# A change to a kernel

A Trainium2 kernel in raw Bass. Each change is traced through the code before it is run; then its result is given, and at the end why.

## The inputs

From the reference program:

~~~python
kernel_name = 'mk_dlrm_tower_d1_rec_r8_f29b60'
~~~

The reference program's inputs, by name, type and shape:

~~~text
r_dense_features: float32 [2048, 128]
ids: int32 [2048, 26]
tbl_0: float32 [1000, 128]
tbl_1: float32 [125000, 128]
tbl_2: float32 [12500, 128]
tbl_3: float32 [1250, 128]
tbl_4: float32 [12500, 128]
tbl_5: float32 [1000, 128]
tbl_6: float32 [1250, 128]
tbl_7: float32 [1000, 128]
tbl_8: float32 [1000, 128]
tbl_9: float32 [1000, 128]
tbl_10: float32 [12500, 128]
tbl_11: float32 [1000, 128]
tbl_12: float32 [1250, 128]
tbl_13: float32 [1250, 128]
tbl_14: float32 [1250, 128]
tbl_15: float32 [1000, 128]
tbl_16: float32 [1000, 128]
tbl_17: float32 [12500, 128]
tbl_18: float32 [1250, 128]
tbl_19: float32 [1250, 128]
tbl_20: float32 [1000, 128]
tbl_21: float32 [1000, 128]
tbl_22: float32 [1250, 128]
tbl_23: float32 [1000, 128]
tbl_24: float32 [1250, 128]
tbl_25: float32 [12500, 128]
W_top1: float32 [607, 512]
b_top1: float32 [512]
W_top2: float32 [512, 256]
b_top2: float32 [256]
W_top3: float32 [256, 1]
~~~

## The kernel

This version passes the check below.

~~~python
from contextlib import ExitStack
import numpy as np
import concourse.bass as bass
from concourse import mybir
F32 = mybir.dt.float32
F32R = mybir.dt.float32r
F16 = mybir.dt.float16
I32 = mybir.dt.int32
ALU = mybir.AluOpType
ACT = mybir.ActivationFunctionType
P = 128
TABLES = 26
N = TABLES + 1
B = 2048
HOT_ROWS = 1000
HOT = 9
ROWS = [1000, 125000, 12500, 1250, 12500, 1000, 1250, 1000, 1000, 1000, 12500, 1000, 1250, 1250, 1250, 1000, 1000,
        12500, 1250, 1250, 1000, 1000, 1250, 1000, 1250, 12500]
HOT_TABLES = [f for f in range(TABLES) if ROWS[f] == HOT_ROWS][:HOT]
GATHERED_TABLES = [f for f in range(TABLES) if f not in HOT_TABLES]
GATHERED = len(GATHERED_TABLES)
FEATURES = [0] + [1 + f for f in GATHERED_TABLES + HOT_TABLES]
HOT_FEATURE = 1 + GATHERED
HOT_P = 125
HOT_STEPS = HOT_ROWS // HOT_P
HOT_CUT = 112
TILE_COUNT = B // P
GROUP = 256
GROUPS = B // GROUP
TILES = GROUP // P
EMBED_SLOTS = 2 * TILES
SLOT_PLACES = N // HOT_STEPS
RAW_PLACES = TILES * SLOT_PLACES + 1
RING = 2
PAIR = 2
PAIR_ROWS = HOT * GROUPS // PAIR
HALF = N // 2
UNITS = HALF + 1
CHUNKS = 3
UNIT_P = UNITS * N // CHUNKS
H1, H2 = 512, 256
H1_CHUNKS, H2_CHUNKS = H1 // P, H2 // P
BLOCK = 4
TILE_BLOCKS = P // BLOCK
GROUP_BLOCKS = GROUP // BLOCK
ROUND_BLOCKS = 16
TILE_ROUNDS = TILE_BLOCKS // ROUND_BLOCKS
ROUNDS = TILES * TILE_ROUNDS
PER_BANK = 4
TILE_BANKS = -(-GATHERED // PER_BANK)
TRANSPOSE_USES = TILES * TILE_BANKS
EVEN_BANKS, ODD_BANKS = -(-TILE_BANKS // 2), TILE_BANKS // 2
SCRATCH = 4096
FIRST_IDS = 2 * TILES
MLP_USES = H1_CHUNKS + H2_CHUNKS + 1
STEPS = [
    "G0 S0 Q0 H0 M0 Q1 Q2 H1 G1 W0 Q3 H2 W1 M1 Q4 M2 W2 H3 W3 M3 D0".split(),
    "G0 Q0 H4 W4 M4 E0 Q1 Q2 H5 W5 G1 Q3 H6 M5 Q4 H7 H8 M6".split(),
]
LAST_STEPS = [
    "G0 S0 Q0 M0 Q1 G1 M1 M2 Q2 M3 D0 Q3 Q4".split(),
    "G0 M4 G1 M5 M6".split(),
]
FIRST_STEPS = "H0 Q0 H1 Q1 H2 H3 Q2 H4 H5 Q3 H6 H7 Q4 E0 H8".split()
def dlrm_tower(nc, dense_t, ids, hot_ids, row_numbers, tables, w1_dense, w1_again, w1_units, b1, w2, b2, w3, identity, late_rows, bounce, y):
    ctx = ExitStack()
    with ctx:
        def sb(name, shape, dtype):
            return ctx.enter_context(nc.sbuf_tensor(name, shape, dtype))
        def ps(name, shape):
            return ctx.enter_context(nc.psum_tensor(name, shape, F32))
        def sem(name):
            return ctx.enter_context(nc.semaphore(name))
        identity_sb = sb("identity_sb", [P, P], F32)
        late_sb = sb("late_sb", [P, HALF], I32)
        w1d_hi = sb("w1d_hi", [P, H1], F32R)
        w1d_lo = sb("w1d_lo", [P, H1], F32R)
        w1u_hi = sb("w1u_hi", [UNIT_P, CHUNKS, H1], F32R)
        w1u_lo = sb("w1u_lo", [UNIT_P, CHUNKS, H1], F32R)
        w2_hi = sb("w2_hi", [P, H1_CHUNKS, H2], F32R)
        w2_lo = sb("w2_lo", [P, H1_CHUNKS, H2], F32R)
        w3_sb = sb("w3_sb", [P, H2_CHUNKS], F32)
        b1_sb = sb("b1_sb", [P, H1_CHUNKS], F32)
        b2_sb = sb("b2_sb", [P, H2_CHUNKS], F32)
        ids_sb = sb("ids_sb", [P, TILE_COUNT, TABLES], I32)
        rows = sb("rows", [P, TILES, GATHERED, P], F32)
        dense_sb = sb("dense_sb", [P, 2, GROUP], F32)
        hot_ids_sb = sb("hot_ids_sb", [PAIR_ROWS, PAIR * GROUP], F16)
        selector = sb("selector", [PAIR_ROWS, PAIR_ROWS], F16)
        row_numbers_sb = sb("row_numbers_sb", [HOT_P, HOT_STEPS], F32)
        table_hi = sb("table_hi", [HOT_P, HOT, HOT_STEPS, P], F32R)
        table_lo = sb("table_lo", [HOT_P, HOT, HOT_STEPS, P], F32R)
        one_hot = sb("one_hot", [HOT_P, RING, HOT_STEPS, GROUP], F32R)
        embed_t = sb("embed_t", [P, EMBED_SLOTS, P, N], F32)
        units = sb("units", [P, 2, UNITS, GROUP_BLOCKS], F32)
        packed_hi = sb("packed_hi", [UNIT_P, BLOCK, CHUNKS, GROUP_BLOCKS], F32R)
        packed_lo = sb("packed_lo", [UNIT_P, BLOCK, CHUNKS, GROUP_BLOCKS], F32R)
        dense_hi = sb("dense_hi", [P, BLOCK, GROUP_BLOCKS], F32R)
        dense_lo = sb("dense_lo", [P, BLOCK, GROUP_BLOCKS], F32R)
        hidden1_hi = sb("hidden1_hi", [P, H1_CHUNKS, GROUP], F32R)
        hidden1_lo = sb("hidden1_lo", [P, H1_CHUNKS, GROUP], F32R)
        scratch = sb("scratch", [P, 4, GROUP], F32)
        hidden2_first = sb("hidden2_first", [P, GROUP], F32)
        y_sb = sb("y_sb", [1, 2, GROUP], F32)
        def by_chunk(at):
            return at.rearrange("p (s c q) -> p s c q", s=BLOCK, c=CHUNKS)
        packed_raw = by_chunk(scratch[0:UNIT_P, 0:CHUNKS, :].rearrange("p c b -> p (c b)"))
        hidden1_raw = scratch[:, 0:2, :]
        last_packed_raw = by_chunk(rows[0:UNIT_P, 0, 0:2 * CHUNKS, :].rearrange("p c d -> p (c d)"))
        hidden2 = [hidden2_first[:, :], scratch[:, CHUNKS, :]]
        spare = [embed_t[0:HOT_P, slot].rearrange("p b f -> p (b f)") for slot in range(TILES, EMBED_SLOTS)]
        places = [x[:, at * HOT_STEPS * P:(at + 1) * HOT_STEPS * P] for x in spare for at in range(SLOT_PLACES)]
        places.append(scratch[0:HOT_P, :, :].rearrange("p c b -> p (c b)"))
        raw_tables = [places[k % RAW_PLACES].rearrange("p (j d) -> p j d", d=P) for k in range(HOT)]
        landing = [scratch[:, 0:2, :].rearrange("p c b -> p (c b)"), scratch[:, 2:4, :].rearrange("p c b -> p (c b)"),
                   units[:, 1].rearrange("p k q -> p (k q)")[:, 0:H1]]
        w1d_sb, w1a_sb = landing[0], landing[1]
        transpose_ps = ps("transpose_ps", [P, 2, PER_BANK, P])
        gram_ps = ps("gram_ps", [P, 2, 512])
        hot_ids_ps = ps("hot_ids_ps", [P, 512])
        hot_ps = ps("hot_ps", [P, 512])
        mlp_ps = ps("mlp_ps", [P, 2, 512])
        weights_loaded = sem("weights_loaded")
        pieces_loaded = sem("pieces_loaded")
        const_loaded = sem("const_loaded")
        late_loaded = sem("late_loaded")
        ids_loaded = [sem("first_ids_loaded"), sem("other_ids_loaded")]
        gathered = [[sem(f"gathered{i}_{u}") for u in range(TILE_BANKS)] for i in range(TILES)]
        dense_loaded = sem("dense_loaded")
        dense_placed = sem("dense_placed")
        raw_loaded = [sem(f"raw_loaded{k}") for k in range(HOT)]
        hi_split = sem("hi_split")
        lo_split = sem("lo_split")
        hot_ids_loaded = sem("hot_ids_loaded")
        selector_ready = sem("selector_ready")
        hot_ids_ready = sem("hot_ids_ready")
        one_hot_ready = sem("one_hot_ready")
        hot_ready = sem("hot_ready")
        hot_copied = sem("hot_copied")
        banks_zeroed = sem("banks_zeroed")
        weights_hi = sem("weights_hi")
        weights_lo = sem("weights_lo")
        w1_summed = sem("w1_summed")
        transposed = sem("transposed")
        even_copied = sem("even_copied")
        odd_copied = sem("odd_copied")
        gram_ready = sem("gram_ready")
        late_copied = sem("late_copied")
        early_copied = sem("early_copied")
        units_stored = sem("units_stored")
        units_packed = sem("units_packed")
        dense_split_hi = sem("dense_split_hi")
        dense_split_lo = sem("dense_split_lo")
        last_units_hi = sem("last_units_hi")
        last_units_lo = sem("last_units_lo")
        units_hi = sem("units_hi")
        units_lo = sem("units_lo")
        hidden1_split = sem("hidden1_split")
        mlp_ready = sem("mlp_ready")
        mlp_copied = sem("mlp_copied")
        y_stored = [sem(f"y_stored{i}") for i in range(2)]
        pieces = [(landing[c][0:UNIT_P], w1u_hi[:, c, :], w1u_lo[:, c, :]) for c in range(CHUNKS)]
        pieces.append((scratch[:, :, :], w2_hi[:, :, :], w2_lo[:, :, :]))
        pieces.append((w1d_sb, w1d_hi[:, :], w1d_lo[:, :]))
        def features(u):
            return range(1 + u * GATHERED // TILE_BANKS, 1 + (u + 1) * GATHERED // TILE_BANKS)
        def embed_slot(g, t2):
            return (TILES * g + t2) % EMBED_SLOTS
        def over_group(g, f):
            first = embed_slot(g, 0)
            return embed_t[:, first:first + TILES, :, f]
        def dense_group(g):
            return dense_sb[:, g % 2, :]
        def dense_columns(g):
            return dense_group(g).rearrange("p (q s) -> p s q", s=BLOCK)
        def gram_slot(i, first, last):
            return gram_ps[:, i % 2, 0:ROUND_BLOCKS * N].rearrange("p (q m) -> p q m", m=N)[:, :, first:last]
        def hot_bank(n):
            return hot_ps[:, 0:GROUP] if n % 2 == 0 else mlp_ps[:, 1, 0:GROUP]
        def mlp_bank(g, m):
            if g == GROUPS - 1 and 2 <= m < H1_CHUNKS:
                return gram_ps[:, m % 2, 0:GROUP]
            return mlp_ps[:, m % 2, 0:GROUP]
        def bank_copies(tile, u):
            return tile * (EVEN_BANKS if u % 2 == 0 else ODD_BANKS) + u // 2 + 1
        def embed_source(t2, u):
            return transpose_ps[:, (t2 * TILE_BANKS + u) % 2, 0:len(features(u)), :]
        def embed_target(g, t2, u):
            f = features(u)
            return embed_t[:, embed_slot(g, t2), :, f[0]:f[-1] + 1].rearrange("p b n -> p n b")
        def unit_slot(buf, r, first, last):
            return units[:, buf, first:last, r * ROUND_BLOCKS:(r + 1) * ROUND_BLOCKS].rearrange("p k q -> p q k")
        block = ctx.enter_context(nc.Block())
        @block.sync
        def _(sp):
            def load_ids(part, tiles):
                sp.dma_start(ids_sb[:, tiles, :], ids[:, tiles, :]).then_inc(ids_loaded[part], 16)
            def load_dense(g):
                if g >= 2:
                    sp.wait_ge(dense_placed, g - 1)
                    sp.wait_ge(dense_split_lo, g - 1)
                sp.dma_start(dense_group(g), dense_t[:, g * GROUP:(g + 1) * GROUP]).then_inc(dense_loaded, 16)
            def load_hot_table(k):
                if k >= RAW_PLACES:
                    sp.wait_ge(lo_split, k - RAW_PLACES + 1)
                for p in (slice(0, HOT_CUT), slice(HOT_CUT, HOT_P)):
                    sp.dma_start(raw_tables[k][p],
                                 tables[HOT_TABLES[k]].rearrange("(p j) d -> p j d", p=HOT_P)[p]).then_inc(raw_loaded[k], 16)
            def pack(g, buf, landing):
                sp.wait_ge(early_copied, ROUNDS * (g + 1))
                sp.dma_start(bounce, units[:, buf].rearrange("p k q -> p (k q)")).then_inc(units_stored, 16)
                sp.wait_ge(units_stored, 16 * (g + 1))
                by_row = bounce.rearrange("(s n) x -> s (n x)", s=BLOCK)[:, 0:N * UNITS * GROUP_BLOCKS]
                sp.dma_start(landing.rearrange("p s c q -> p s (c q)"),
                             by_row.rearrange("s (p x) -> p s x", p=UNIT_P)).then_inc(units_packed, 16)
            def store_y(g):
                sp.wait_ge(mlp_copied, MLP_USES * (g + 1) + 1)
                sp.dma_start(y[g * GROUP:(g + 1) * GROUP, :].rearrange("b c -> c b"), y_sb[:, g % 2, :]).then_inc(y_stored[g % 2], 16)
            load_ids(0, slice(0, FIRST_IDS))
            sp.dma_start(identity_sb[:, :], identity).then_inc(const_loaded, 16)
            sp.dma_start(row_numbers_sb[:, :], row_numbers).then_inc(const_loaded, 16)
            load_hot_table(0)
            load_hot_table(1)
            load_ids(1, slice(FIRST_IDS, TILE_COUNT))
            load_dense(0)
            sp.dma_start(late_sb[:, :], late_rows).then_inc(late_loaded, 16)
            for k in range(2, min(HOT, RAW_PLACES)):
                load_hot_table(k)
            sp.dma_start(b1_sb[:, :], b1).then_inc(weights_loaded, 16)
            sp.dma_start(b2_sb[:, :], b2).then_inc(weights_loaded, 16)
            sp.dma_start(w3_sb[:, :], w3).then_inc(weights_loaded, 16)
            for k in range(RAW_PLACES, HOT):
                load_hot_table(k)
            load_dense(1)
            sp.wait_ge(lo_split, HOT)
            for c in range(CHUNKS):
                sp.dma_start(pieces[c][0], w1_units.rearrange("(p c) h -> c p h", c=CHUNKS)[c]).then_inc(pieces_loaded, 16)
            sp.wait_ge(weights_lo, CHUNKS)
            sp.dma_start(scratch[:, :, :], w2.rearrange("(c p) h -> p c h", p=P)).then_inc(weights_loaded, 16)
            sp.wait_ge(weights_lo, CHUNKS + 1)
            sp.dma_start(w1d_sb, w1_dense).then_inc(weights_loaded, 16)
            sp.dma_start(w1a_sb, w1_again).then_inc(weights_loaded, 16)
            sp.wait_ge(weights_lo, len(pieces))
            for g in range(GROUPS - 1):
                if g + 2 < GROUPS:
                    load_dense(g + 2)
                pack(g, g % 2, packed_raw)
                if g >= 1:
                    store_y(g - 1)
            store_y(GROUPS - 2)
            sp.wait_ge(units_packed, 16 * (GROUPS - 1))
            pack(GROUPS - 1, 1, last_packed_raw)
            store_y(GROUPS - 1)
            for stored in y_stored:
                sp.wait_ge(stored, 16 * GROUPS // 2)
        @block.gpsimd
        def _(pool):
            def gather(tile):
                t2 = tile % TILES
                if tile == 0:
                    pool.wait_ge(ids_loaded[0], 16)
                elif tile == FIRST_IDS:
                    pool.wait_ge(ids_loaded[1], 16)
                for u in range(TILE_BANKS):
                    if tile >= TILES:
                        pool.wait_ge(transposed, TILE_BANKS * (tile - TILES) + u + 1)
                    for f in features(u):
                        table = GATHERED_TABLES[f - 1]
                        nc.gpsimd.indirect_dma_start(
                            rows[:, t2, f - 1, :], None, tables[table],
                            bass.IndirectOffsetOnAxis(ids_sb[:, tile, table:table + 1], 0)).then_inc(gathered[t2][u], 16)
            nc.gpsimd.dma_start(hot_ids_sb[:, :], hot_ids).then_inc(hot_ids_loaded, 16)
            for tile in range(TILE_COUNT):
                gather(tile)
        def next_tile(g, buf, t2):
            return (g, buf, 1) if t2 == 0 else (g + 1, 1 - buf, 0)
        @block.scalar
        def _(act):
            def embed_copy(g, buf, t2, u):
                act.wait_ge(transposed, TRANSPOSE_USES * g + t2 * TILE_BANKS + u + 1)
                nc.scalar.copy(embed_target(g, t2, u), embed_source(t2, u)).then_inc(even_copied, 1)
            def mlp_copy(g, buf, m):
                act.wait_ge(mlp_ready, MLP_USES * g + m + 1)
                src = mlp_bank(g, m)
                if m < H1_CHUNKS:
                    if m >= 2:
                        act.wait_ge(hidden1_split, H1_CHUNKS * g + m - 1)
                    nc.scalar.activation(hidden1_raw[:, m % 2, :], src, ACT.Relu, bias=b1_sb[:, m:m + 1])
                    nc.scalar.activation(hidden1_hi[:, m, :], src, ACT.Relu, bias=b1_sb[:, m:m + 1]).then_inc(mlp_copied, 1)
                elif m < H1_CHUNKS + H2_CHUNKS:
                    c = m - H1_CHUNKS
                    nc.scalar.activation(hidden2[c].rearrange("p (q s) -> p s q", s=BLOCK),
                                         src.rearrange("p (s q) -> p s q", s=BLOCK),
                                         ACT.Relu, bias=b2_sb[:, c:c + 1]).then_inc(mlp_copied, 1)
                else:
                    if g >= 2:
                        act.wait_ge(y_stored[g % 2], 16 * (g // 2))
                    nc.scalar.copy(y_sb[:, g % 2, :], src[0:1, :]).then_inc(mlp_copied, 1)
            def dense_place(g):
                act.wait_ge(dense_loaded, 16 * (g + 1))
                if g >= 2:
                    act.wait_ge(gram_ready, ROUNDS * (g - 1))
                nc.scalar.copy(over_group(g, 0), dense_group(g).rearrange("p (t b) -> p t b", t=TILES)).then_inc(dense_placed, 1)
            def dense_upper(g):
                if g >= 1:
                    act.wait_ge(mlp_ready, MLP_USES * (g - 1) + H1_CHUNKS)
                nc.scalar.copy(dense_hi[:, :, :], dense_columns(g)).then_inc(dense_split_hi, 1)
            def units_upper(g, landing=packed_raw):
                act.wait_ge(units_packed, 16 * (g + 1))
                nc.scalar.copy(packed_hi[:, :, :, :], landing).then_inc(units_hi, 1)
            def late_columns(g, buf, r):
                act.wait_ge(gram_ready, ROUNDS * g + r + 1)
                nc.scalar.copy(unit_slot(buf, r, 0, UNITS), gram_slot(r, HALF, N)).then_inc(late_copied, 1)
            def hot_copy(g, k, buf):
                act.wait_ge(hot_ready, HOT * g + k + 1)
                out = over_group(g, HOT_FEATURE + k)
                nc.scalar.copy(out, hot_bank(k).rearrange("p (t b) -> p t b", t=TILES)).then_inc(hot_copied, 1)
            def group(g, buf, steps, mlp_before=True):
                for t2 in range(TILES):
                    for step, n in [(x[0], int(x[1:])) for x in steps[t2]]:
                        if step == "G":
                            late_columns(g, buf, t2 * TILE_ROUNDS + n)
                        elif step == "Q" and n % 2 == 0:
                            embed_copy(*next_tile(g, buf, t2), n)
                        elif step == "H":
                            hot_copy(g + 1, n, 1 - buf)
                        elif step == "E":
                            dense_place(g + 1)
                        elif step == "D":
                            dense_upper(g)
                        elif step == "S" and mlp_before:
                            units_upper(g - 1)
                        elif step == "M" and mlp_before:
                            mlp_copy(g - 1, 1 - buf, n)
                        elif step == "W" and not mlp_before and n < len(pieces):
                            weights_upper(n)
            act.sem_inc(mlp_copied, 1)
            def split_hi(k):
                act.wait_ge(raw_loaded[k], 16 * 2)
                nc.scalar.copy(table_hi[:, k], raw_tables[k]).then_inc(hi_split, 1)
            def weights_upper(n):
                if n < CHUNKS:
                    act.wait_ge(pieces_loaded, 16 * CHUNKS)
                elif n == CHUNKS:
                    act.wait_ge(weights_loaded, 16 * 4)
                else:
                    act.wait_ge(w1_summed, 1)
                loaded, hi, _ = pieces[n]
                nc.scalar.copy(hi, loaded).then_inc(weights_hi, 1)
            split_hi(0)
            for step, n in [(x[0], int(x[1:])) for x in FIRST_STEPS]:
                if step == "H":
                    if n + 1 < HOT:
                        split_hi(n + 1)
                    hot_copy(0, n, 0)
                elif step == "E":
                    dense_place(0)
                elif n % 2 == 0:
                    embed_copy(0, 0, 0, n)
            group(0, 0, STEPS, False)
            for i in range(GROUPS // 2 - 1):
                group(2 * i + 1, 1, STEPS)
                group(2 * i + 2, 0, STEPS)
            group(GROUPS - 1, 1, LAST_STEPS)
            act.wait_ge(units_packed, 16 * GROUPS)
            for c in range(CHUNKS):
                nc.scalar.copy(packed_hi[:, :, c, :], last_packed_raw[:, :, c, :]).then_inc(last_units_hi, 1)
            for m in range(MLP_USES):
                mlp_copy(GROUPS - 1, 1, m)
        @block.vector
        def _(dve):
            def early_columns(g, buf, r):
                dve.wait_ge(late_copied, ROUNDS * g + r + 1)
                rows_taken = late_sb[:, None, :].to_broadcast([P, ROUND_BLOCKS, HALF])
                nc.vector.copy_predicated(unit_slot(buf, r, 1, UNITS), rows_taken, gram_slot(r, 0, HALF)).then_inc(
                    early_copied, 1)
            def make_one_hot(k):
                if k >= RING:
                    dve.wait_ge(hot_ready, k - RING + 1)
                if k % PAIR == 0:
                    dve.wait_ge(hot_ids_ready, k // PAIR + 1)
                ids = hot_ids_ps[0:HOT_P, None, k % PAIR * GROUP:(k % PAIR + 1) * GROUP]
                nc.vector.tensor_tensor(one_hot[:, k % RING], ids.to_broadcast([HOT_P, HOT_STEPS, GROUP]),
                                        row_numbers_sb[:, :, None].to_broadcast([HOT_P, HOT_STEPS, GROUP]),
                                        ALU.is_equal).then_inc(one_hot_ready, 1)
            def embed_copy(g, buf, t2, u):
                dve.wait_ge(transposed, TRANSPOSE_USES * g + t2 * TILE_BANKS + u + 1)
                nc.vector.tensor_copy(embed_target(g, t2, u), embed_source(t2, u)).then_inc(odd_copied, 1)
            def lower(whole, hi, lo):
                return nc.vector.tensor_tensor(lo, whole, hi.bitcast(F32), ALU.subtract)
            def split_lo(k):
                dve.wait_ge(hi_split, k + 1)
                lower(raw_tables[k], table_hi[:, k], table_lo[:, k]).then_inc(lo_split, 1)
            def dense_lower(g):
                dve.wait_ge(dense_split_hi, g + 1)
                lower(dense_columns(g), dense_hi[:, :, :], dense_lo[:, :, :]).then_inc(dense_split_lo, 1)
            def units_lower(g, landing=packed_raw):
                dve.wait_ge(units_hi, g + 1)
                lower(landing, packed_hi[:, :, :, :], packed_lo[:, :, :, :]).then_inc(units_lo, 1)
            def hidden1_lower(g, m):
                dve.wait_ge(mlp_copied, MLP_USES * g + m + 2)
                lower(hidden1_raw[:, m % 2, :], hidden1_hi[:, m, :], hidden1_lo[:, m, :]).then_inc(hidden1_split, 1)
            def group(g, buf, steps, mlp_before=True):
                for t2 in range(TILES):
                    for step, n in [(x[0], int(x[1:])) for x in steps[t2]]:
                        if step == "G":
                            early_columns(g, buf, t2 * TILE_ROUNDS + n)
                        elif step == "Q" and n % 2 == 1:
                            embed_copy(*next_tile(g, buf, t2), n)
                        elif step == "H" and HOT * (g + 1) + n + RING < GROUPS * HOT:
                            make_one_hot(HOT * (g + 1) + n + RING)
                        elif step == "D":
                            dense_lower(g)
                        elif step == "S" and mlp_before:
                            units_lower(g - 1)
                        elif step == "M" and mlp_before and n < H1_CHUNKS:
                            hidden1_lower(g - 1, n)
                        elif step == "W" and not mlp_before and n <= CHUNKS:
                            dve.wait_ge(weights_hi, n + 1)
                            lower(*pieces[n]).then_inc(weights_lo, 1)
                        elif step == "W" and not mlp_before and n == len(pieces):
                            dve.wait_ge(weights_hi, n)
                            lower(*pieces[n - 1]).then_inc(weights_lo, 1)
                        elif step == "W" and not mlp_before:
                            dve.wait_ge(weights_loaded, 16 * 6)
                            nc.vector.tensor_tensor(w1d_sb, w1d_sb, w1a_sb, ALU.add).then_inc(w1_summed, 1)
            nc.vector.memset(gram_ps[:, :, :], 0.0).then_inc(banks_zeroed, 1)
            dve.wait_ge(const_loaded, 16 * 2)
            nc.vector.tensor_copy(selector[:, :], identity_sb[0:PAIR_ROWS, 0:PAIR_ROWS]).then_inc(selector_ready, 1)
            make_one_hot(0)
            split_lo(0)
            make_one_hot(1)
            for step, n in [(x[0], int(x[1:])) for x in FIRST_STEPS]:
                if step == "H":
                    if n + 1 < HOT:
                        split_lo(n + 1)
                    make_one_hot(n + RING)
                elif step == "Q" and n % 2 == 1:
                    embed_copy(0, 0, 0, n)
            dve.wait_ge(late_loaded, 16)
            group(0, 0, STEPS, False)
            for i in range(GROUPS // 2 - 1):
                group(2 * i + 1, 1, STEPS)
                group(2 * i + 2, 0, STEPS)
            group(GROUPS - 1, 1, LAST_STEPS)
            for c in range(CHUNKS):
                dve.wait_ge(last_units_hi, c + 1)
                lower(last_packed_raw[:, :, c, :], packed_hi[:, :, c, :], packed_lo[:, :, c, :]).then_inc(last_units_lo, 1)
            for m in range(H1_CHUNKS):
                hidden1_lower(GROUPS - 1, m)
        @block.tensor
        def _(pe):
            odd_bank = {"tables": 0, "stages": 0}
            ids_bank = {"next": None}
            def transposes(g, buf, t2, u):
                tile = TILES * g + t2
                pe.wait_ge(gathered[t2][u], 16 * len(features(u)) * (g + 1))
                if u >= 2:
                    pe.wait_ge(even_copied if u % 2 == 0 else odd_copied, bank_copies(tile, u - 2))
                elif tile >= 1:
                    last = u + TILE_BANKS - 2
                    pe.wait_ge(even_copied if last % 2 == 0 else odd_copied, bank_copies(tile - 1, last))
                for i, f in enumerate(features(u)):
                    last = nc.tensor.transpose(transpose_ps[:, (t2 * TILE_BANKS + u) % 2, i, :], rows[:, t2, f - 1, :], identity_sb[:, :])
                last.then_inc(transposed, 1)
            def broadcast_ids(pair):
                if pair >= 1:
                    pe.wait_ge(one_hot_ready, PAIR * pair)
                ids_bank["next"] = None
                nc.tensor.matmul(hot_ids_ps[0:HOT_P, :],
                                 selector[:, pair:pair + 1].to_broadcast([PAIR_ROWS, HOT_P]), hot_ids_sb[:, :],
                                 start=True, stop=True).then_inc(hot_ids_ready, 1)
            def look_up(g, n):
                k = g * HOT + n
                spread_next_ids()
                pe.wait_ge(one_hot_ready, k + 1)
                if g == 0:
                    pe.wait_ge(lo_split, n + 1)
                if n == 0 and k >= 1:
                    pe.wait_ge(hot_copied, k)
                elif k >= 2:
                    pe.wait_ge(hot_copied, k - 1)
                if n % 2 == 1 and odd_bank["stages"]:
                    pe.wait_ge(mlp_copied, odd_bank["stages"])
                for step in range(HOT_STEPS):
                    for table in (table_hi, table_lo):
                        last = nc.tensor.matmul(hot_bank(n), table[:, n, step, :], one_hot[:, k % RING, step, :],
                                                start=(step == 0 and table is table_hi),
                                                stop=(step == HOT_STEPS - 1 and table is table_lo))
                last.then_inc(hot_ready, 1)
                if n % 2 == 1:
                    odd_bank["tables"] = k + 1
                if k % PAIR == 0 and k + PAIR < GROUPS * HOT:
                    ids_bank["next"] = k // PAIR + 1
            def spread_next_ids():
                if ids_bank["next"] is not None:
                    broadcast_ids(ids_bank["next"])
            def gram(g, buf, t2, n, first):
                r = t2 * TILE_ROUNDS + n
                if n == 0:
                    pe.wait_ge(even_copied, bank_copies(TILES * g + t2, TILE_BANKS - 1))
                    pe.wait_ge(odd_copied, bank_copies(TILES * g + t2, TILE_BANKS - 2))
                    pe.wait_ge(hot_copied, HOT * (g + 1))
                    pe.wait_ge(dense_placed, g + 1)
                if not (first and r < 2):
                    pe.wait_ge(early_copied, ROUNDS * g + r - 1)
                slot = embed_slot(g, t2)
                for q in range(ROUND_BLOCKS):
                    for s in range(BLOCK):
                        b = (n * ROUND_BLOCKS + q) * BLOCK + s
                        last = nc.tensor.matmul(gram_ps[32 * s:32 * s + N, r % 2, q * N:(q + 1) * N],
                                                embed_t[:, slot, b, :], embed_t[:, slot, b, :], start=True, stop=True)
                last.then_inc(gram_ready, 1)
            def three_products(out, w, x, start, stop):
                nc.tensor.matmul(out, w[0], x[0], start=start, stop=False)
                nc.tensor.matmul(out, w[0], x[1], start=False, stop=False)
                return nc.tensor.matmul(out, w[1], x[0], start=False, stop=stop)
            def mlp(g, buf, m):
                out = mlp_bank(g, m)
                need = H1_CHUNKS + H2_CHUNKS if m == H1_CHUNKS + H2_CHUNKS else max(m - 1, 0)
                pe.wait_ge(mlp_copied, MLP_USES * g + need + 1)
                if m % 2 == 1:
                    pe.wait_ge(hot_copied, odd_bank["tables"])
                    odd_bank["stages"] = MLP_USES * g + m + 2
                if m < H1_CHUNKS:
                    h = slice(m * P, (m + 1) * P)
                    if m == 0:
                        pe.wait_ge(dense_split_lo, g + 1)
                    three_products(out, (w1d_hi[:, h], w1d_lo[:, h]), (dense_hi[:, :, :], dense_lo[:, :, :]), True, False)
                    if m == 0:
                        pe.wait_ge(units_lo, g + 1)
                    for c in range(CHUNKS):
                        last = three_products(out, (w1u_hi[:, c, h], w1u_lo[:, c, h]),
                                              (packed_hi[:, :, c, :], packed_lo[:, :, c, :]), False, c == CHUNKS - 1)
                elif m < H1_CHUNKS + H2_CHUNKS:
                    h = slice((m - H1_CHUNKS) * P, (m - H1_CHUNKS + 1) * P)
                    for c in range(H1_CHUNKS):
                        if m == H1_CHUNKS:
                            pe.wait_ge(hidden1_split, H1_CHUNKS * g + c + 1)
                        last = three_products(out, (w2_hi[:, c, h], w2_lo[:, c, h]),
                                              (hidden1_hi[:, c, :], hidden1_lo[:, c, :]), c == 0, c == H1_CHUNKS - 1)
                else:
                    for c in range(H2_CHUNKS):
                        last = nc.tensor.matmul(out[0:1, :], w3_sb[:, c:c + 1], hidden2[c],
                                                start=(c == 0), stop=(c == H2_CHUNKS - 1))
                last.then_inc(mlp_ready, 1)
            def last_mlp():
                g = GROUPS - 1
                pe.wait_ge(dense_split_lo, g + 1)
                pe.wait_ge(mlp_copied, MLP_USES * g + 1)
                for m in range(H1_CHUNKS):
                    if m == 2:
                        pe.wait_ge(early_copied, ROUNDS * GROUPS)
                    h = slice(m * P, (m + 1) * P)
                    three_products(mlp_bank(g, m), (w1d_hi[:, h], w1d_lo[:, h]), (dense_hi[:, :, :], dense_lo[:, :, :]), True, False)
                for m in range(H1_CHUNKS):
                    h = slice(m * P, (m + 1) * P)
                    for c in range(CHUNKS):
                        if m == 0:
                            pe.wait_ge(last_units_lo, c + 1)
                        last = three_products(mlp_bank(g, m), (w1u_hi[:, c, h], w1u_lo[:, c, h]),
                                              (packed_hi[:, :, c, :], packed_lo[:, :, c, :]), False, c == CHUNKS - 1)
                    last.then_inc(mlp_ready, 1)
                for part in (range(H1_CHUNKS - 1), range(H1_CHUNKS - 1, H1_CHUNKS)):
                    for m in range(H1_CHUNKS, H1_CHUNKS + H2_CHUNKS):
                        if part[0] == 0:
                            pe.wait_ge(mlp_copied, MLP_USES * g + m - H1_CHUNKS + 2)
                        h = slice((m - H1_CHUNKS) * P, (m - H1_CHUNKS + 1) * P)
                        for c in part:
                            if m == H1_CHUNKS:
                                pe.wait_ge(hidden1_split, H1_CHUNKS * g + c + 1)
                            last = three_products(mlp_bank(g, m), (w2_hi[:, c, h], w2_lo[:, c, h]),
                                                  (hidden1_hi[:, c, :], hidden1_lo[:, c, :]), c == 0, c == H1_CHUNKS - 1)
                        if part[-1] == H1_CHUNKS - 1:
                            last.then_inc(mlp_ready, 1)
                mlp(g, 1, MLP_USES - 1)
            def group(g, buf, steps, first=False):
                for t2 in range(TILES):
                    for step, n in [(x[0], int(x[1:])) for x in steps[t2]]:
                        if step == "G":
                            gram(g, buf, t2, n, first)
                        elif step == "Q":
                            transposes(*next_tile(g, buf, t2), n)
                        elif step == "H":
                            look_up(g + 1, n)
                        elif step == "M" and not first:
                            mlp(g - 1, 1 - buf, n)
                        if step in "GQM":
                            spread_next_ids()
            pe.wait_ge(const_loaded, 16 * 2)
            pe.wait_ge(selector_ready, 1)
            pe.wait_ge(hot_ids_loaded, 16)
            broadcast_ids(0)
            for step, n in [(x[0], int(x[1:])) for x in FIRST_STEPS]:
                if step == "H":
                    look_up(0, n)
                elif step == "Q":
                    transposes(0, 0, 0, n)
                    spread_next_ids()
            pe.wait_ge(banks_zeroed, 1)
            group(0, 0, STEPS, first=True)
            pe.wait_ge(weights_loaded, 16 * 6)
            pe.wait_ge(weights_lo, len(pieces))
            for i in range(GROUPS // 2 - 1):
                group(2 * i + 1, 1, STEPS)
                group(2 * i + 2, 0, STEPS)
            group(GROUPS - 1, 1, LAST_STEPS)
            last_mlp()
def unit_rows():
    def pair(i, j):
        i, j = min(i, j), max(i, j)
        return P + i * N - i * (i + 1) // 2 + (j - i - 1)
    seen, rows = set(), -np.ones((N, UNITS), int)
    for k in range(UNITS):
        for n in range(N):
            m = k - 1 if k and k <= n < k + HALF else HALF + k
            row = pair(FEATURES[n], FEATURES[m]) if n != m else -1
            if row not in seen | {-1}:
                seen.add(row)
                rows[n, k] = row
    assert len(seen) == N * (N - 1) // 2
    return rows.reshape(-1)
def by_partition(x):
    return np.ascontiguousarray(x.reshape(-1, P).T)
def kernel(**inputs):
    import concourse.bacc as bacc
    from concourse.bass_utils import run_bass_kernel_spmd
    a = {name: np.asarray(x) for name, x in inputs.items()}
    pairs = P + N * (N - 1) // 2
    w1 = a["W_top1"]
    where = unit_rows()
    w1_units = np.zeros((UNITS * N, H1), w1.dtype)
    w1_units[where >= 0] = w1[where[where >= 0]]
    late = np.zeros((BLOCK, 32, HALF), np.int32)
    for k in range(1, UNITS):
        late[:, k:k + HALF, k - 1] = 1
    given = {
        "dense_t": np.ascontiguousarray(a["r_dense_features"].T),
        "ids": np.ascontiguousarray(a["ids"].reshape(TILE_COUNT, P, TABLES).transpose(1, 0, 2)), "hot_ids": np.ascontiguousarray(a["ids"].T[HOT_TABLES].reshape(HOT, GROUPS, GROUP).transpose(1, 0, 2)).reshape(
            PAIR_ROWS, PAIR * GROUP),
        "row_numbers": np.arange(HOT_ROWS, dtype=np.float32).reshape(HOT_P, HOT_STEPS),
        **{f"table{f}": a[f"tbl_{f}"] for f in range(TABLES)},
        "w1_dense": np.ascontiguousarray(w1[0:P]), "w1_again": np.ascontiguousarray(w1[pairs:]), "w1_units": w1_units,
        "b1": by_partition(a["b_top1"]), "w2": a["W_top2"], "b2": by_partition(a["b_top2"]), "w3": by_partition(a["W_top3"]),
        "identity": np.eye(P, dtype=np.float32), "late_rows": late.reshape(P, HALF),
    }
    nc = bacc.Bacc("TRN2", target_bir_lowering=False, num_devices=1, dynamic_dma_scratch_size=SCRATCH)
    aps = {n: nc.dram_tensor(n, x.shape, mybir.dt.from_np(x.dtype), kind="ExternalInput").ap() for n, x in given.items()}
    y = nc.dram_tensor("y", (B, 1), F32, kind="ExternalOutput").ap()
    bounce = nc.dram_tensor("bounce", (P, UNITS * GROUP_BLOCKS), F32, kind="Internal").ap()
    tables = [aps.pop(f"table{f}") for f in range(TABLES)]
    dlrm_tower(nc, tables=tables, bounce=bounce, y=y, **aps)
    result = run_bass_kernel_spmd(nc, [given], core_ids=[0])
    return result.results[0]["y"]
~~~

## The check

Each version is built for the chip and then run in the instruction-level simulator with its race detector on. The run must end, and the outputs must be finite and agree with the reference within bounds. A version can fail by a data race, a semaphore race, a deadlock, NaN or inf, wrong values, a read of memory that it has not written, or a refusal by the build. The simulator fills memory that was never written with NaN and refuses most reads of bytes that still belong to an earlier tile.

## Change 1, to the kernel above

~~~diff
--- before.py
+++ after.py
@@ -120,6 +120,12 @@
         hot_ids_ps = ps("hot_ids_ps", [P, 512])
         hot_ps = ps("hot_ps", [P, 512])
         mlp_ps = ps("mlp_ps", [P, 2, 512])
+        table_copy = gram_ps[0:HOT_P, :, :].rearrange("p a b -> p (a b)").rearrange("p (j d) -> p j d", d=P)
+        def half_of(at):
+            return at.rearrange("p (s c q) -> p s c q", s=BLOCK // 2, c=CHUNKS)
+        HALF_PACKED = BLOCK // 2 * CHUNKS * GROUP_BLOCKS
+        packed_copy = [half_of(gram_ps[0:UNIT_P, 1, 0:HALF_PACKED]), half_of(mlp_ps[0:UNIT_P, 0, 0:HALF_PACKED])]
+        packed_half = [slice(0, BLOCK // 2), slice(BLOCK // 2, BLOCK)]
         weights_loaded = sem("weights_loaded")
         pieces_loaded = sem("pieces_loaded")
         const_loaded = sem("const_loaded")
@@ -307,6 +313,8 @@
                 nc.scalar.copy(dense_hi[:, :, :], dense_columns(g)).then_inc(dense_split_hi, 1)
             def units_upper(g, landing=packed_raw):
                 act.wait_ge(units_packed, 16 * (g + 1))
+                for copy, s in zip(packed_copy, packed_half):
+                    nc.scalar.copy(copy, landing[:, s])
                 nc.scalar.copy(packed_hi[:, :, :, :], landing).then_inc(units_hi, 1)
             def late_columns(g, buf, r):
                 act.wait_ge(gram_ready, ROUNDS * g + r + 1)
@@ -337,6 +345,11 @@
             act.sem_inc(mlp_copied, 1)
             def split_hi(k):
                 act.wait_ge(raw_loaded[k], 16 * 2)
+                if k == 0:
+                    act.wait_ge(banks_zeroed, 1)
+                else:
+                    act.wait_ge(lo_split, k)
+                nc.scalar.copy(table_copy, raw_tables[k])
                 nc.scalar.copy(table_hi[:, k], raw_tables[k]).then_inc(hi_split, 1)
             def weights_upper(n):
                 if n < CHUNKS:
@@ -390,13 +403,15 @@
                 return nc.vector.tensor_tensor(lo, whole, hi.bitcast(F32), ALU.subtract)
             def split_lo(k):
                 dve.wait_ge(hi_split, k + 1)
-                lower(raw_tables[k], table_hi[:, k], table_lo[:, k]).then_inc(lo_split, 1)
+                lower(table_copy, table_hi[:, k], table_lo[:, k]).then_inc(lo_split, 1)
             def dense_lower(g):
                 dve.wait_ge(dense_split_hi, g + 1)
                 lower(dense_columns(g), dense_hi[:, :, :], dense_lo[:, :, :]).then_inc(dense_split_lo, 1)
-            def units_lower(g, landing=packed_raw):
+            def units_lower(g):
                 dve.wait_ge(units_hi, g + 1)
-                lower(landing, packed_hi[:, :, :, :], packed_lo[:, :, :, :]).then_inc(units_lo, 1)
+                for copy, s in zip(packed_copy, packed_half):
+                    last = lower(copy, packed_hi[:, s], packed_lo[:, s])
+                last.then_inc(units_lo, 1)
             def hidden1_lower(g, m):
                 dve.wait_ge(mlp_copied, MLP_USES * g + m + 2)
                 lower(hidden1_raw[:, m % 2, :], hidden1_hi[:, m, :], hidden1_lo[:, m, :]).then_inc(hidden1_split, 1)
@@ -504,6 +519,8 @@
                     pe.wait_ge(dense_placed, g + 1)
                 if not (first and r < 2):
                     pe.wait_ge(early_copied, ROUNDS * g + r - 1)
+                if r == 1 and not first:
+                    pe.wait_ge(units_lo, g)
                 slot = embed_slot(g, t2)
                 for q in range(ROUND_BLOCKS):
                     for s in range(BLOCK):
@@ -526,9 +543,8 @@
                     h = slice(m * P, (m + 1) * P)
                     if m == 0:
                         pe.wait_ge(dense_split_lo, g + 1)
+                        pe.wait_ge(units_lo, g + 1)
                     three_products(out, (w1d_hi[:, h], w1d_lo[:, h]), (dense_hi[:, :, :], dense_lo[:, :, :]), True, False)
-                    if m == 0:
-                        pe.wait_ge(units_lo, g + 1)
                     for c in range(CHUNKS):
                         last = three_products(out, (w1u_hi[:, c, h], w1u_lo[:, c, h]),
                                               (packed_hi[:, :, c, :], packed_lo[:, :, c, :]), False, c == CHUNKS - 1)
~~~

### Trace

1. Hunks in order.
 - Names: `table_copy` is `gram_ps[0:125]`, both banks, viewed [125, 8, 128]. `packed_copy` is two [126, 2, 3, 64] views, in `gram_ps` bank 1 and `mlp_ps` bank 0. `packed_half` is two slices of the s axis.
 - `units_upper`: two ScalarE copies into `packed_copy` before the `packed_hi` copy.
 - `split_hi`: a wait on `banks_zeroed` or `lo_split`, and a copy into `table_copy`.
 - `split_lo`, `units_lower`: the vector engine reads the PSUM copies instead of SBUF; `units_lower` becomes two instructions and loses its `landing` parameter.
 - `gram`: a wait on `units_lo >= g` at r == 1, except in the first group.
 - `mlp`: the `units_lo` wait moves ahead of the dense products.

2. Shapes. `HOT_STEPS * P` = 8·128 = 1024 fp32, exactly the two 512-element banks of `gram_ps`. `UNIT_P` = 14·27/3 = 126. `HALF_PACKED` = 2·3·64 = 384, inside one bank. `landing[:, s]` is [126, 2, 3, 64], as are `packed_hi[:, s]` and `packed_lo[:, s]`. No PSUM is allocated, since all are views of existing tensors.

3. Operand legality. ScalarE writes fp32 to PSUM, a 4-byte dtype. The Trainium skill's PSUM page limits a VectorE instruction to one PSUM tensor input; `lower(table_copy, table_hi[:, k], ...)` has one PSUM and one SBUF input, and the halves of `units_lower` likewise. The one-bank limit is on matmul outputs; `memset(gram_ps[:, :, :], 0.0)` is already one engine instruction over both banks. All starts are at partition 0. Legal.

4. Start-up, first trips. `split_hi(0)` waits `banks_zeroed >= 1`, incremented by the memset, the vector engine's first instruction, which waits on nothing. It then writes `table_copy`, then `table_hi[:, 0]` with `hi_split` = 1. `split_lo(0)` waits `hi_split >= 1`. Does that increment cover the unsignalled copy before it? The PSUM page calls the ScalarE queue strict FIFO, and the increment sits on a later ScalarE engine instruction that streams the same 1024 elements; the consumer is another engine waiting on a completion. The race needs the earlier instruction to finish after the later one, which in-order execution on that engine does not give.

5. Reuse of `table_copy`. `split_hi(1)` waits `lo_split >= 1`, so `split_lo(0)` has finished reading. Middle: `split_hi(5)` waits 5, reached by `split_lo(4)`. Last: `split_hi(8)` waits 8, reached by `split_lo(7)`. One buffer with a full handshake each way.

6. Can that handshake form a cycle? ScalarE reaches `split_hi(n+1)` at step Hn, before `hot_copy(0, n)`. It needs `split_lo(n)`, which the vector engine issues at step H(n-1), after `make_one_hot(n)`, which waits `hot_ready >= n - 1`, that is look-up n-2. For n = 4: look-up 2 needs `lo_split` 3, `one_hot_ready` 3 and `hot_copied` 1, all from earlier steps. Odd `embed_copy` steps in between wait on transposes queued after earlier look-ups: Q1 follows look-up 1, which needs `lo_split` 2, and `split_lo(1)` is issued at H0. For n = 0, `split_lo(0)` sits behind `make_one_hot(0)`, which needs `broadcast_ids(0)`; that needs `selector_ready` and three loads only. Every wait points to an earlier step; no cycle.

7. Raw table buffers. The vector engine no longer reads them. `load_hot_table(7)` waits `lo_split >= 1`, which follows `hi_split` 1, after both ScalarE reads of place 0. The places alias `embed_t` slots 2 and 3: vector writes to slot 2 begin in group 0, after `split_lo(8)` waited `hi_split >= 9`; ScalarE writes follow its own reads. Loads into `scratch` wait `lo_split >= 9`. Ordered.

8. First gram against `table_copy`. The tensor engine's `look_up(0, 8)` waits `lo_split >= 9` before `group(0, ...)`, so every read of `table_copy` is over before `gram(0, r=0)` writes either bank.

9. The zeros are overwritten: does a reader depend on them? `gram` writes partitions 32s to 32s+26; `late_columns` copies all 128 partitions, so rows 27 to 31 of each quadrant, as far as the copies reach, now carry table values, later packed values, in `units`. These are finite. `pack` stores all of `units`, but `by_row` keeps `0:N*UNITS*GROUP_BLOCKS` per quadrant, 27 of 32 rows, so the five rows are dropped. Gram matmuls use `start=True`, so the covered elements are overwritten. Harmless.

10. `packed_copy[0]`, gram bank 1. At group g, S0 runs `units_upper(g-1)`, waiting `units_packed >= 16·g`. That load follows the wait `early_copied >= 4·g` in `pack(g-1)`, so `early_columns(g-1, 3)`, the last bank 1 reader, is done; `late_columns(g-1, 3)` precedes it. At the same time `gram(g, 0)`, `late_columns(g, 0)` and `early_columns(g, 0)` use bank 0 only. The next bank 1 writer is `gram(g, 1)`: `if r == 1 and not first: pe.wait_ge(units_lo, g)`. For g = 1 the value is 1 from `units_lower(0)`; g = 4 needs 4; g = 7 needs 7 from `units_lower(6)`, since `LAST_STEPS` holds S0. Round 3 follows round 1 in order. Closed by that wait.

11. `packed_copy[1]`, mlp bank 0. The odd hot tables use `mlp_ps[:, 1]`, so only stages with even m touch bank 0. At g = 1 there is no earlier user. At g = 4 the last user is `mlp(2, 6)`, read by `mlp_copy(2, 6)` at the end of group 3, before S0 in ScalarE order and after its `mlp_ready` wait. The next writer is `mlp(3, 0)`, whose first matmul would overwrite the copy; the moved `pe.wait_ge(units_lo, g + 1)` now precedes it. `units_lo` is incremented on the second `lower`, and VectorE is FIFO too, so the first half is read by then.

12. Does the earlier wait or the gram wait block? `units_lo` needs `units_hi`, which needs `pack(g-1)` and `late_columns(g, 0)`, which needs `gram(g, 0)`. G0 precedes M0, and M0 precedes G1, in `STEPS` and in `LAST_STEPS`. On the vector engine S0 follows only `early_columns(g, 0)`. The sync queue reaches `pack(g-1)` with no wait on group g's M0: `load_dense(g+1)` needs `dense_placed` and `dense_split_lo` at g, and `store_y(g-2)` comes after `pack(g-1)`. No cycle.

13. `scratch` reuse. `hidden1_raw` of group g-1 overwrites the landing only after `mlp_ready`, which follows `units_lo`, and the readers are now ScalarE itself. The next `pack` landing waits `early_copied` of the whole of group g, which follows the gram of round 3 and, before it, `units_lo`. The last group uses `last_packed_raw` and `last_units_lo`; its gram-bank stages wait `early_copied >= 32`. `units_lower` is called with one argument. Numerically the PSUM copies are exact fp32.

14. Weighing: no fault survived. The riskiest new access is the copy into `mlp_ps` bank 0, which `mlp(g-1, 0)` would overwrite; the moved `units_lo` wait closes it, as the r == 1 wait closes gram bank 1. The forecast is a pass, with the remaining doubt on the unsignalled first copies, which rest on in-order ScalarE and VectorE execution.

Verdict before the run: it passes the check (chance of passing: 90 in 100).

### Result

The version failed with a data race.

~~~text
RaceCondition: Single-core race (core 0)
WRITE(mlp_ps) without proper synchronization with prior op READ(mlp_ps) which is Activation instruction #92, but this WRITE is only synchronized with Activation instructions through #91.
Prior Instruction I-1234 : ACT TensorCopy wait:S[mlp_ready]>=7 out=[dt.float32@y_sb_set:[[512, 1], [1, 256]]] in=[dt.float32@mlp_ps_set:[[1024, 1], [1, 256]]]  update:S[mlp_copied]++1
Current Instruction I-1239 : ACT TensorCopy out=[dt.float32@mlp_ps_set:[[1024, 126], [1, 384]]] in=[dt.float32@scratch_set+384:[[1024, 126], [1, 384]]] 
~~~

## Trying a fix

The message sets I-1239, a ScalarE write of 384 elements on 126 partitions of `mlp_ps` from `scratch_set+384`, against I-1234, a ScalarE read of `mlp_ps` into `y_sb`. I-1234, Activation #92, is `mlp_copy(0, 6)`, waiting `mlp_ready` 7; I-1239 is the second copy that change 1 put into `units_upper(1)`, at S0 of group 2. The write is ordered only through #91, whose `mlp_copied` increment the tensor engine awaited. Nothing awaits the increment of #92: step 11 relied on ScalarE order, which does not count as synchronization. A repair must await the increment of `mlp_copy(g-1, 6)` before `units_upper(g)` writes bank 0: `mlp_copied >= MLP_USES * g + 1`. The gram bank copy is already ordered through `units_packed`, and `table_copy` through `lo_split`.

~~~diff
--- before.py
+++ after.py
@@ -314,4 +314,5 @@
             def units_upper(g, landing=packed_raw):
                 act.wait_ge(units_packed, 16 * (g + 1))
+                act.wait_ge(mlp_copied, MLP_USES * g + 1)
                 for copy, s in zip(packed_copy, packed_half):
                     nc.scalar.copy(copy, landing[:, s])
~~~

The wait asks for 1 at g = 0, which the initial `sem_inc` supplies, 8 at g = 1 and 43 at g = 6, each reached by the preceding group's `mlp_copy` at M6. All increments of `mlp_copied` come from ScalarE, and the later ones follow the wait, so neither a deadlock nor a semaphore race should arise. The remaining risk is a hidden fault on a later PSUM reuse; the `units_lo` waits appear to cover those. A pass is expected. Chance of passing: 90 in 100.

The patched version passed the check.

The pass confirms that awaiting the read's increment closes the fault; the patched version was not run on a chip. It is real ordering. The wait also holds the gram-bank copy, which did not need it; between the two copies would do. Nor must it be the increment of `mlp_copy(g-1, 6)`: that of a later ScalarE instruction would do, as `hi_split` covers the unsignalled copy before it. "Nothing awaits the increment of #92" holds only of the waits that lead to the write: `mlp(1, 0)` and `store_y(0)` await 8. Counting ScalarE instructions, #91 is H8's copy, which raises `hot_copied`, not `mlp_copied`.

## Why change 1 failed

The deciding rule behind the message: an earlier read on the same engine counts as finished, for a later write there, only through a wait or an explicit drain. Before the change only the tensor engine overwrote this bank, behind the `mlp_copied` waits of `mlp` and `last_mlp`.

On a chip (not run) harm is unlikely. The Trainium skill's PSUM page calls ScalarE's queue strict FIFO, and a late-column copy and the first packed copy stand between read and write.

The trace in hindsight. Step 11 met the right pair and closed it wrongly: the reader comes "before S0 in ScalarE order and after its `mlp_ready` wait". The `mlp_ready` wait orders the matmul before the read; it says nothing about when the read ends. The trip tried at g = 4 already held the unordered pair.

The printed code showed it: `units_upper` waits only on `units_packed`, while `mlp` guards the same bank with `mlp_copied`. Step 10 did trace such a chain for gram bank 1, through `early_copied` and `units_packed`. Bank 0 had none.

Step 14 named `mlp_ps` bank 0 as the riskiest access but weighed only the later overwrite by `mlp(g-1, 0)`. Step 7's "ScalarE writes follow its own reads" leans on the same argument, though the `lo_split` chain orders those accesses. The unsignalled first copies that step 14 doubted remain in the patched version, which passed.

To carry over. When a change makes an engine write memory that the same engine read earlier, trace a semaphore chain to the new write from the completion increment of that read or of a later compute instruction on that engine, or find an explicit drain of that engine between the two. For such a write, program order alone does not satisfy this race detector.
